# A change to a kernel

A Trainium2 kernel in raw Bass. Each change is traced through the code before it is run; then its result is given, and at the end why.

## The inputs

From the reference program:

~~~python
kernel_name = 'mk_vit_tower_postln_d2_tok_img256_r4_8ef08d'
~~~

The reference program's inputs, by name, type and shape:

~~~text
x: float32 [64, 1, 84, 84]
L0_tok_W: float32 [7, 64]
L0_tok_b: float32 [64]
L0_attn_Q: float32 [64, 64]
L0_attn_K: float32 [64, 64]
L0_attn_V: float32 [64, 64]
L0_ffn_Wr: float32 [64, 8]
L0_ffn_br: float32 [8]
L0_ffn_W1: float32 [8, 64, 64]
L0_ffn_b1: float32 [8, 64]
L0_ffn_g1: float32 [8, 64]
L0_ffn_be1: float32 [8, 64]
L0_ffn_m1: float32 [8, 64]
L0_ffn_v1: float32 [8, 64]
L0_ffn_W2: float32 [8, 64, 64]
L0_ffn_b2: float32 [8, 64]
L0_ffn_g2: float32 [8, 64]
L0_ffn_be2: float32 [8, 64]
L0_ffn_m2: float32 [8, 64]
L0_ffn_v2: float32 [8, 64]
L0_ffn_Wo: float32 [8, 64, 64]
L0_ffn_bo: float32 [8, 64]
L1_attn_E: float32 [64, 256]
L1_attn_Dx: float32 [256, 64]
L1_attn_Dy: float32 [256, 64]
L1_ffn_W_gat: float32 [64, 16]
L1_ffn_att_src: float32 [4, 4]
L1_ffn_att_dst: float32 [4, 4]
L1_ffn_b_gat: float32 [16]
L1_ffn_ln_gamma: float32 [16]
L1_ffn_ln_beta: float32 [16]
L1_ffn_W1: float32 [4, 64, 128]
L1_ffn_b1: float32 [4, 128]
L1_ffn_W2: float32 [4, 128, 64]
L1_ffn_b2: float32 [4, 64]
L1_ffn_edge_index: int32 [2, 262144]
~~~

## The kernel

This version passes the check below. Parts that the changes do not touch are left out, as marked.

~~~python
from contextlib import ExitStack
import numpy as np
import concourse.bass as bass
from concourse import mybir
ALU = mybir.AluOpType
ACT = mybir.ActivationFunctionType
F32 = mybir.dt.float32
BF16 = mybir.dt.bfloat16
I32 = mybir.dt.int32
AX_X = mybir.AxisListType.X
B, IMG = 64, 84
T, D = 64, 64
NTOK = B * T
P = 128
NC = NTOK // P
TILE = 512
NT = NTOK // TILE
CPT = TILE // P
NG = NT // 2
# ... lines 20 to 23 left out
HEADS = 4
# ... lines 25 to 28 left out
FAR = NTOK - 1
# ... lines 30 to 43 left out
PART = 256
# ... lines 45 to 97 left out
class Steps:
    def __init__(self, eng, sem, base=0):
        self.eng, self.sem, self.base, self.n = eng, sem, base, 0
    def then(self, ins):
        self.mark(ins)
        self.wait()
    def wait(self):
        self.eng.wait_ge(self.sem, self.base + self.n)
    def close(self, per):
        assert self.n < per
        self.wait()
        self.eng.sem_inc(self.sem, per - self.n)
    def mark(self, ins):
        ins.then_inc(self.sem, 1)
        self.n += 1
        return self.n
# ... lines 114 to 118 left out
    st.sb = lambda name, shape, dt=F32: st.enter_context(nc.sbuf_tensor(name, shape, dt))
# ... lines 120 to 122 left out
    G.semaphores.append(nc.alloc_semaphore(name=name))
# ... lines 124 to 128 left out
    G.semaphores = []
LG = 4
LC = NC // LG
class LayerNorm:
# ... lines 133 to 147 left out
    def add_squares(self, dve):
        self.steps = Steps(dve, self.own)
        for g in range(LG):
            c = slice(g * LC, (g + 1) * LC)
            dve.wait_ge(self.squared, g + 1)
            ins = dve.tensor_reduce(self.sum[:, c], self.sq[:, c, :], AX_X, ALU.add)
            self.steps.mark(ins)
    def sum_ready_for_act(self, dve):
        self.steps.wait()
        dve.sem_inc(self.sum_ready, 1)
    def scale(self, dve):
        dve.wait_ge(self.std_ready, 1)
        self.steps.then(dve.reciprocal(self.inv[:, :], self.std[:, :]))
        for g in range(LG):
            c = slice(g * LC, (g + 1) * LC)
            dve.tensor_tensor(self.out[:, c, :], self.x[:, c, :],
                              self.inv[:, c].unsqueeze(2).to_broadcast([P, LC, D]),
                              ALU.mult).then_inc(self.normed, 1)
    def squares(self, act):
        for g in range(LG):
            c = slice(g * LC, (g + 1) * LC)
# ... lines 169 to 176 left out
def centre(dve, own, x, total, shape):
    own.then(dve.tensor_reduce(total, x, AX_X, ALU.add))
    own.then(dve.scalar_tensor_tensor(out=x, in0=total.unsqueeze(len(shape) - 1).to_broadcast(shape), scalar=-1.0 / D,
                                      in1=x, op0=ALU.mult, op1=ALU.add))
def rows_of(u):
    return slice(u * D, (u + 1) * D)
def chunks_of(g, u):
    return slice(g * GC + u, (g + 1) * GC, 2)
class ToFeatures:
# ... lines 186 to 210 left out
    def wait(self, eng):
        eng.wait_ge(self.kept_act, NG // 2)
        eng.wait_ge(self.kept_dve, NG // 2)
def tokens_and_counts(nc, G, A):
    with stage(nc, G) as st:
        X = st.sb("images", [IMG, B, IMG])
# ... lines 217 to 228 left out
        e_i = spare[:, 0:4 * EW].bitcast(I32).rearrange("p (s w) -> p s w", s=2)
        srcf, dstf, tmp = (spare[:, (4 + 2 * i) * EW:(6 + 2 * i) * EW].bitcast(F32) for i in range(3))
        bin_i, loc_i = (spare[:, (10 + 2 * i) * EW:(12 + 2 * i) * EW].bitcast(I32) for i in range(2))
# ... lines 232 to 240 left out
        r_i = st.sb("rounds_tmp", [P, 1], I32)
# ... lines 242 to 258 left out
        with nc.Block() as block:
# ... lines 260 to 270 left out
            def _(act):
# ... lines 272 to 292 left out
                for j in range(8):
                    act.wait_ge(h_mm, j + 1)
                    act.activation(G.hT[:, :].rearrange("d (r j) -> d r j", j=8)[:, :, j],
                                   G.bank[1 + j % 7][:, 0:NTOK // 16], ACT.Identity, bias=bias[:, 0:1]
# ... lines 297 to 306 left out
            def _(pe):
# ... lines 308 to 321 left out
                def embed(j):
                    if j == 7:
                        pe.wait_ge(h_act, 1)
                    for v in range(NOP):
                        y = Y[:, v, :, :].rearrange("w (r u b) i -> w u r (b i)", u=2, b=2)
                        for u in range(2):
                            ins = pe.matmul(G.bank[1 + j % 7][rows_of(u), 0:NTOK // 16], Wj[:, j * NOP + v, :],
# ... lines 329 to 358 left out
            def _(dve):
# ... lines 360 to 363 left out
                o.then(dve.tensor_scalar(tmp[:, :], srcf[:, :], float(FAR), None, ALU.is_lt))
# ... lines 365 to 372 left out
                o.then(dve.scalar_tensor_tensor(out=tmp[:, :], in0=dstf[:, :], scalar=float(NTOK), in1=tmp[:, :],
                                                op0=ALU.is_lt, op1=ALU.mult))
                dve.tensor_reduce(near_n[:, :], tmp[:, :], AX_X, ALU.add).then_inc(near_s, 1)
                o.then(dve.scalar_tensor_tensor(out=srcf[:, :], in0=bin_i[:, :], scalar=float(NTOK), in1=srcf[:, :],
# ... lines 377 to 386 left out
                def one_hots(q):
                    for half_of, at in ((hi, 0), (lo, 64)):
                        x = half_of[:, q * W:(q + 1) * W].rearrange("p (b i) -> p b i", i=RUN)
                        for v in range(64):
                            ins = dve.tensor_scalar(hot[q % 2][:, :, at + v, :], x, float(v), None, ALU.is_equal)
# ... lines 392 to 398 left out
                o.wait()
# ... lines 400 to 402 left out
                o.wait()
# ... lines 404 to 410 left out
                o.then(dve.tensor_scalar(left_max[:, :], left_max[:, :], 0.0, None, ALU.is_ge))
# ... lines 412 to 429 left out
def scatter_last_batch(G, A, pool, scat, rounds):
    m, n = batch_rounds(G, pool)
    for j in rounds:
        with pool.If(m - n * RB > j - RB):
            scatter_round(G, A, pool, j, scat)
def wait_for_scatter(G, pool, scat, rounds):
    m, n = batch_rounds(G, pool)
    for j in rounds:
        with pool.If(m - n * RB > j - RB):
            if j == rounds[-1]:
                pool.wait_ge(scat, 256 * len(rounds))
            else:
                with pool.If(m - n * RB < j + 2 - RB):
                    pool.wait_ge(scat, 256 * (j - rounds[0] + 1))
def attention0_and_sort(nc, G, A):
    with stage(nc, G) as st:
# ... lines 446 to 451 left out
        Z = st.sb("z", [P, NTOK // 2])
# ... lines 453 to 471 left out
        iota = st.sb("bins_iota", [P, P], BF16)
# ... lines 473 to 479 left out
        k_i = st.sb("key_i", [P, SORTED], I32)
        full_i = st.sb("bin_raw_i", [P, SORTED], I32)
        bin_i = st.sb("bin_i", [P, SORTED], I32)
        loc_i = st.sb("loc_i", [P, SORTED], I32)
        pad = st.sb("pad_f", [P, SORTED])
        pad_i = st.sb("pad_i", [P, SORTED], I32)
# ... lines 486 to 490 left out
        rank_i = st.sb("rank_i", [P, SORTED], I32)
# ... lines 492 to 495 left out
        p_i = st.sb("parts_i", [P, 1], I32)
        iota_s, c_in, none_s, none_in = st.sem("iota_s"), st.sem("later_in"), st.sem("empty_ready"), st.sem("emptied")
# ... lines 498 to 506 left out
        with nc.Block() as block:
            @block.gpsimd
            def _(pool):
                pool.iota(iota[:, :], [[1, P]], base=0, channel_multiplier=0,
                          allow_small_or_imprecise_dtypes=True).then_inc(iota_s, 1)
                pool.wait_ge(none_in, 16)
                m, n = batch_rounds(G, pool)
                with pool.Fori(0, n) as b:
                    pool.wait_ge(idx_s, b + 1)
                    pool.sem_inc(seen, 1)
                    with pool.If(n - b > 1):
# ... lines 518 to 539 left out
            def _(pe):
# ... lines 541 to 552 left out
                for g in range(NG):
                    pe.wait_ge(z_act, g + 1)
                    for i in range(CPT):
                        c = slice((g * CPT + i) * P, (g * CPT + i + 1) * P)
# ... lines 557 to 562 left out
                for g in range(NG):
                    pe.wait_ge(s_max, (g + 1) * GC)
                    for i in range(CPT):
                        c = slice((g * CPT + i) * P, (g * CPT + i + 1) * P)
# ... lines 567 to 572 left out
                pe.wait_ge(hv_act, NT)
# ... lines 574 to 579 left out
                with pe.Fori(0, n) as b:
# ... lines 581 to 586 left out
                    for js in ASKED:
                        with pe.If(m - b * RB > js[0]):
# ... lines 589 to 595 left out
                    for js in ASKED:
                        with pe.If(m - b * RB > js[0]):
                            total_rounds(js)
                    with pe.If(n - b > 1):
# ... lines 600 to 604 left out
                for k in range(NT):
# ... lines 606 to 611 left out
                for k in range(4):
                    pe.wait_ge(t_act, NT)
# ... lines 614 to 620 left out
            def _(act):
# ... lines 622 to 636 left out
                for k in range(NT):
# ... lines 638 to 643 left out
            def _(dve):
# ... lines 645 to 652 left out
                f0.wait()
                dve.wait_ge(iota_s, 1)
                m, n = batch_rounds(G, dve)
                wide = dve.value_load(G.wide[0:1, 0:1], min_val=0, max_val=1)
                def rounds_of(o, b, work):
                    for j in range(ALWAYS):
                        work(j)
                    o.wait()
                    dve.sem_inc(seen_dve, 1)
                    for js in ASKED:
                        at, j = o.n, js[0]
                        with dve.If(m - b * RB > j):
                            for i in js:
                                work(i)
                            o.wait()
                            dve.sem_inc(seen_dve, 1)
                        with dve.If(m - b * RB < j + 1):
                            dve.wait_ge(o.sem, o.base + at)
                            dve.sem_inc(o.sem, o.n - at)
                def sort_batch(o, b):
# ... lines 673 to 683 left out
                    for is_wide, keys in ((0, cand), (1, both)):
                        at = o.n
                        with dve.If(wide > 0) if is_wide else dve.If(wide < 1):
                            rounds_of(o, b, sort_round(keys))
                        with dve.If(wide < 1) if is_wide else dve.If(wide > 0):
                            dve.wait_ge(o.sem, o.base + at)
                            dve.sem_inc(o.sem, o.n - at)
                    o.wait()
# ... lines 692 to 708 left out
                with dve.Fori(0, n) as b:
# ... lines 710 to 716 left out
                    o.then(dve.tensor_copy(bin_b[:, :, :], full_i[:, :].unsqueeze(2).to_broadcast([P, SORTED, 2])))
                    dve.sem_inc(seen_dve, 1)
                    def one_hots(j):
                        c = slice(16 * j, 16 * j + 16)
                        o.then(dve.tensor_tensor(
                            hot[:, c, :].rearrange("p t (b i) -> p t b i", i=2),
                            iota[:, :].rearrange("p (b i) -> p b i", i=2).unsqueeze(1).to_broadcast([P, 16, P // 2, 2]),
                            bin_b[:, c, :].unsqueeze(2).to_broadcast([P, 16, P // 2, 2]), ALU.is_equal))
# ... lines 725 to 728 left out
                    for js in ASKED:
                        here = o.n
                        with dve.If(m - b * RB > js[0]):
# ... lines 732 to 734 left out
                        with dve.If(m - b * RB < js[0] + 1):
                            dve.wait_ge(own, o.base + here)
                            dve.sem_inc(own, len(js))
                            dve.sem_inc(hot_s, len(js))
                    o.wait()
# ... lines 740 to 744 left out
                    o.mark(dve.tensor_tensor(cont[:, 1:SORTED], bin_f[:, 1:SORTED], bin_f[:, 0:SORTED - 1],
                                             ALU.is_equal))
                    o.then(dve.tensor_scalar(k_i[:, :], k_i[:, :], NTOK - 1, None, ALU.bitwise_and))
# ... lines 748 to 756 left out
                    def look_up(j):
                        o.wait()
# ... lines 759 to 764 left out
                    o.wait()
# ... lines 766 to 770 left out
                    at = o.n
                    with dve.If(n - b > 1):
                        sort_batch(o, b + 1)
                        dve.sem_inc(seen_dve, 1)
                    with dve.If(n - b < 2):
                        dve.wait_ge(own, o.base + at)
                        dve.sem_inc(own, o.n - at)
# ... lines 778 to 786 left out
                f.then(dve.tensor_scalar(tmax[:, :], tmx[:, :], float(PART), 1.0, ALU.min, ALU.max))
# ... lines 788 to 798 left out
                for k in range(4):
                    c = slice(8 * k, 8 * k + 8)
                    dve.wait_ge(o_mm, k + 1)
                    oa.then(dve.tensor_tensor(R[:, c, :], G.bank[k][:, :].rearrange("p (c d) -> p c d", d=D),
                                             rinv[:, c].unsqueeze(2).to_broadcast([P, 8, D]), ALU.mult))
# ... lines 804 to 806 left out
class Experts0Weights:
# ... lines 808 to 849 left out
    def constants(self, dve):
# ... lines 851 to 857 left out
        centre(dve, o, self.bo[:, :].unsqueeze(1), self.bo_sum[:, :], [EXP0, 1, D])
    def fold(self, dve, ident):
# ... lines 860 to 875 left out
        o.wait()
def experts0(nc, G, A):
    w = G.e0
    with stage(nc, G) as st:
# ... lines 880 to 901 left out
        G.middle_written = st.sem("slots_written_1")
# ... lines 903 to 905 left out
        with nc.Block() as block:
# ... lines 907 to 993 left out
            def residual(dve, g):
                dve.wait_ge(o_mm, g + 1)
                c = slice(g * GC, (g + 1) * GC)
# ... lines 997 to 1001 left out
            def _(dve):
                o = Steps(dve, own)
                o.then(dve.tensor_reduce(feat[:, 0, :], G.hT[:, :].rearrange("d (b f) -> d f b", f=T), AX_X, ALU.add))
# ... lines 1005 to 1012 left out
                dve.tensor_reduce(gm[:, :], logits, AX_X, ALU.max, negate=True).then_inc(neg_s, 1)
# ... lines 1014 to 1020 left out
                def gated(n, u):
                    g, q = n // NPAIR, n % NPAIR
                    dve.wait_ge(l2_mm, 2 * n + u + 1)
                    dve.scalar_tensor_tensor(
                        out=H2w[:, g % 2, u, q, :].rearrange("p (b f) -> p b f", f=T),
                        in0=G.bank[4 + u][:, :].rearrange("p (b f) -> p b f", f=T), scalar=w.par["low2"][:, u, q:q + 1],
                        in1=wrep[:, u, q, :].unsqueeze(1).to_broadcast([P, TILE // T, T]), op0=ALU.max, op1=ALU.mult
                        ).then_inc(gw_s, 1)
                for n in range(N):
# ... lines 1030 to 1034 left out
                    if g == 0:
                        c = slice(q * GC, (q + 1) * GC)
                        dve.wait_ge(bias_mm, 1)
                        dve.tensor_tensor(G.tm[:, c, :], G.tm[:, c, :], bias.unsqueeze(1).to_broadcast([P, GC, D]),
# ... lines 1039 to 1053 left out
def sort_list(G, dve, o, rounds, seen=None):
    for j in rounds:
        top = G.sorted[:, 8 * j:8 * j + 8]
# ... lines 1057 to 1062 left out
def read_list(G, dve, o):
    o.then(dve.tensor_copy(G.key_i[:, :], G.sorted[:, :]))
    o.mark(dve.tensor_scalar(G.place_i[:, :], G.key_i[:, :], 13, None, ALU.arith_shift_right))
    o.then(dve.tensor_scalar(G.src_i[:, :], G.key_i[:, :], NTOK - 1, None, ALU.bitwise_and))
# ... lines 1067 to 1069 left out
def attention1(nc, G, A):
    with stage(nc, G) as st:
# ... lines 1072 to 1076 left out
        X = st.sb("state_x", [P, NH2, NTOK])
        CH = [NC, P]
        u = st.sb("step_sums", CH)
        first = st.sb("step_is_first", CH)
# ... lines 1081 to 1095 left out
        att = st.sb("gat_att", [P, 2, HEADS * EXP1])
        wa = st.sb("gat_w_att", [P, 2, HEADS * EXP1])
        w_in, wg_s, tab_mm, tab_s = (st.sem("gat_weights_in"), st.sem("gat_w_ready"), st.sem("table_mm"),
                                     st.sem("table_kept"))
        G.table_out = st.sem("table_out")
# ... lines 1101 to 1115 left out
        with nc.Block() as block:
# ... lines 1117 to 1125 left out
            def _(sp):
# ... lines 1127 to 1133 left out
                for i, n in enumerate((A["L1_ffn_att_src"], A["L1_ffn_att_dst"])):
                    sp.dma_start(att[:, i, :], n.rearrange("(o h) e -> o (h e)", o=1).to_broadcast([P, 16])
# ... lines 1136 to 1139 left out
                sp.dma_start(A["table"].rearrange("(c p) f -> p c f", p=P), G.tab[:, :, :]).then_inc(G.table_out, 16)
            @block.tensor
            def _(pe):
# ... lines 1143 to 1164 left out
                def spread(k):
                    for i in range(CPT):
                        c = k * CPT + i
                        ins = pe.matmul(G.bank[2 * (k % 2) + i // 2][:, (i % 2) * 2 * P:(i % 2 + 1) * 2 * P],
                                        G.ident[0:NC, c:c + 1].to_broadcast([NC, P]),
                                        rates[:, :, :].rearrange("c r t -> c (r t)"), start=True, stop=True)
                    ins.then_inc(spread_mm, 1)
                spread(0)
                spread(1)
                for k in range(NT):
# ... lines 1175 to 1177 left out
                    for i in range(CPT):
                        c = slice((k * CPT + i) * P, (k * CPT + i + 1) * P)
# ... lines 1180 to 1183 left out
                    if k + 2 < NT:
                        spread(k + 2)
# ... lines 1186 to 1193 left out
                for k in range(NG):
                    ta.wait_group(pe, k)
                    for g in range(NH2):
                        for u in range(2):
                            n, r = 4 * k + 2 * g + u, rows_of(u)
                            if n == 4:
                                ta.wait(pe)
# ... lines 1201 to 1216 left out
                th.wait(pe)
# ... lines 1218 to 1224 left out
            def _(act):
                for n in range(2 * NT):
# ... lines 1227 to 1240 left out
            def _(dve):
# ... lines 1242 to 1246 left out
                for g in range(LG):
                    c = slice(g * LC, (g + 1) * LC)
                    dve.tensor_tensor(lnv[:, c, :], G.tm[:, c, :], v_rate[:, c].unsqueeze(2).to_broadcast([P, LC, D]),
# ... lines 1250 to 1253 left out
                o.then(dve.tensor_tensor(wa[:, :, :], att[:, :, :], Wg[:, 0:16].unsqueeze(1).to_broadcast([P, 2, 16]),
                                         ALU.mult))
                dve.tensor_reduce(Wg[:, 16:24], wa[:, :, :].rearrange("d s (h e) -> d (s h) e", e=EXP1), AX_X,
# ... lines 1257 to 1259 left out
                o.mark(dve.memset(first[:, :], 1.0))
                o.wait()
                o.then(dve.memset(first[:, ::T], 0.0))
# ... lines 1263 to 1266 left out
                o.then(dve.tensor_tensor_scan(peak[:, :], first[:, :], u[:, :], 0.0, ALU.mult, ALU.max))
                o.then(dve.tensor_scalar(small[:, :], peak[:, :], L1_EPS, DECAY / L1_EPS - 1.0, ALU.is_lt, ALU.mult))
                o.mark(dve.tensor_copy(by_image(gain, 1, 5), by_image(small, 0, 4)))
                o.mark(dve.scalar_tensor_tensor(out=by_image(gain, 5, T), in0=by_image(peak, 0, T - 5), scalar=0.0,
                                                in1=by_image(small, 4, T - 1), op0=ALU.is_equal, op1=ALU.mult))
                o.mark(dve.memset(gain[:, ::T], -1.0))
                o.wait()
# ... lines 1274 to 1279 left out
                o.wait()
                o.then(dve.tensor_scalar(total[:, :], total[:, :], L1_EPS, None, ALU.max))
                o.then(dve.reciprocal(rates[:, 0, :], total[:, :]))
                o.then(dve.scalar_tensor_tensor(out=rates[:, 1, :], in0=rates[:, 0, :], scalar=DECAY, in1=first[:, :],
                                                op0=ALU.mult, op1=ALU.mult))
                dve.sem_inc(rate_s, 1)
                def mask(k):
                    dve.wait_ge(st_mm, k + 1)
                    dve.tensor_tensor(SM[:, k * CPT:(k + 1) * CPT, :],
                                      G.bank[4 + k % 4][:, :].rearrange("p (c t) -> p c t", t=P),
                                      decay[:, :].unsqueeze(1).to_broadcast([P, CPT, P]), ALU.mult).then_inc(sm_s, 1)
                for k in range(NT):
                    dve.wait_ge(spread_mm, k + 1)
                    for h in range(2):
# ... lines 1294 to 1299 left out
                        o.wait()
# ... lines 1301 to 1304 left out
                    o.wait()
# ... lines 1306 to 1308 left out
                mask(NT - 1)
# ... lines 1310 to 1314 left out
                for n in range(2 * NT):
# ... lines 1316 to 1320 left out
                lna.steps.wait()
# ... lines 1322 to 1332 left out
                lnw.steps.wait()
# ... lines 1334 to 1337 left out
                for g in range(LG):
                    c = slice(g * LC, (g + 1) * LC)
# ... lines 1340 to 1343 left out
                for odd in range(2):
                    dve.wait_ge(tab_mm, 1)
                    dve.tensor_copy(G.tab[:, odd::2, :], G.bank[4 + odd][:, 0:NC // 2 * ROW].rearrange(
                        "p (c f) -> p c f", f=ROW)).then_inc(tab_s, 1)
def graph_fill(nc, G, A):
    with stage(nc, G) as st:
        slot = st.sb("fill_slot", [P, 8])
        full = st.sb("fill_full", [P, 8])
        f_i = st.sb("fill_full_i", [P, 8], I32)
        s_i = st.sb("fill_slot_i", [P, 8], I32)
        bin_i = st.sb("fill_bin", [P, 8], I32)
        idx = st.sb("fill_index", [P, 8], I32)
        minus = st.sb("fill_value", [P, 8])
        own, idx_s, out_s, iota_s = (st.sem("fill_dve_steps"), st.sem("fill_index_ready"), st.sem("fill_written"),
# ... lines 1358 to 1360 left out
        with nc.Block() as block:
            @block.gpsimd
            def _(pool):
                pool.iota(s_i[:, :], [[1, 8]], base=0, channel_multiplier=0).then_inc(iota_s, 1)
                pool.iota(bin_i[:, :], [[0, 8]], base=0, channel_multiplier=1).then_inc(iota_s, 1)
                n = pool.value_load(G.passes[0:1, 0:1], min_val=1, max_val=NEDGE // PART)
                with pool.If(n > 1):
                    with pool.Fori(0, (n - 1) * per) as i:
# ... lines 1369 to 1376 left out
            @block.vector
            def _(dve):
                dve.wait_ge(iota_s, 2)
                o = Steps(dve, own)
                o.mark(dve.memset(minus[:, :], -1.0))
                o.mark(dve.tensor_scalar(bin_i[:, :], bin_i[:, :], BIN_BITS, None, ALU.logical_shift_left))
                o.then(dve.tensor_copy(slot[:, :], s_i[:, :]))
                o.then(dve.tensor_scalar(slot[:, :], slot[:, :], float(PART), None, ALU.add))
                start, PER = o.n, 16
                n = dve.value_load(G.passes[0:1, 0:1], min_val=1, max_val=NEDGE // PART)
                with dve.If(n > 1):
                    with dve.Fori(0, (n - 1) * per) as i:
                        r = Steps(dve, own, i * PER + start)
                        r.then(dve.tensor_scalar(full[:, :], slot[:, :], G.n_bin[:, 0:1], None, ALU.is_lt))
                        r.mark(dve.tensor_copy(f_i[:, :], full[:, :]))
                        r.then(dve.tensor_copy(s_i[:, :], slot[:, :]))
                        r.mark(dve.tensor_scalar(f_i[:, :], f_i[:, :], BIN_BITS + 8, None, ALU.logical_shift_left))
                        r.then(dve.tensor_tensor(s_i[:, :], s_i[:, :], bin_i[:, :], ALU.bitwise_or))
                        r.then(dve.tensor_tensor(idx[:, :], s_i[:, :], f_i[:, :], ALU.bitwise_or))
                        dve.sem_inc(idx_s, 1)
                        r.then(dve.tensor_scalar(slot[:, :], slot[:, :], 8.0, None, ALU.add))
                        dve.wait_ge(done, i + 1)
                        r.close(PER)
def graph_and_experts(nc, G, A):
    with stage(nc, G) as st:
        sb, sem = st.sb, st.sem
        W1 = sb("e1_w1", [P, EXP1, HID1])
        b1 = sb("e1_b1", [HID1, EXP1])
        W2 = sb("e1_w2", [HID1, EXP1, D])
        b2 = sb("e1_b2", [P, EXP1 * D])
        W2s, b2s = sb("e1_w2_sum", [HID1, EXP1]), sb("e1_b2_sum", [P, EXP1])
# ... lines 1408 to 1415 stand in the diff
        cont = sb("same_as_before", [P, PART])
        contb = sb("same_as_after", [P, PART])
        mc = sb("before_penalty", [P, PART])
        mb = sb("after_penalty", [P, PART])
        endf = sb("segment_end", [P, NC])
        have = sb("node_has_edges", [P, NC])
        no = sb("no_edges_penalty", [P, NC])
        end_i = sb("segment_end_i", [P, NC], I32)
        Gt = G.gathered
        AS = sb("edge_src", [P, HEADS, PART])
        AD = sb("edge_dst", [P, HEADS, PART])
        MF = sb("edge_max", [P, HEADS, PART])
# ... lines 1428 to 1434 stand in the diff
        N = sb("node_rows", [P, NC, ROW])
        m_run = sb("node_max", [P, NC, HEADS])
        m_new = sb("node_max_new", [P, NC, HEADS])
        den = sb("node_den", [P, NC, HEADS])
        agg = sb("node_agg", [P, NC, 16])
        lr = [sb(f"node_lrelu{i}", [P, NC, HEADS]) for i in range(3)]
        zz = sb("node_z", [P, 3, NC, HEADS])
        t16 = sb("node_t16", [P, NC, 16])
        gp = {n: sb("gat_" + n, [P, 16]) for n in ("bias", "gamma", "beta")}
        before = sb("expert_before", [P, 16])
        s1, s2, s3 = sb("gate_s1", [P, NC]), sb("gate_s2", [P, NC]), sb("gate_s3", [P, NC])
        sc, ex, rk = sb("gate_scores", [P, NC, EXP1]), sb("gate_exp", [P, NC, EXP1]), sb("gate_rank", [P, NC, EXP1])
        p1, p2 = sb("gate_pairs", [P, NC, EXP1, EXP1]), sb("gate_pairs2", [P, NC, EXP1, EXP1])
        list_ready = sem("list_ready")
        par_in, iota_s, own0, own = sem("gat_params_in"), sem("list_iotas"), sem("graph_dve_setup"), sem("graph_dve_steps")
        list_free, list_in, sort_s = sem("list_free"), sem("list_in"), sem("list_sorting")
        gat, seen, seen_dve = sem("rows_gathered"), sem("pool_seen"), sem("dve_seen")
        dif_s, w_s, rows_s, rows_out, ends_in = (sem("exponents_ready"), sem("weights_ready"), sem("segment_rows_ready"),
                                                 sem("segment_rows_out"), sem("node_rows_in"))
        nd_s, ne_s = sem("rescale_exponents"), sem("rescales_ready")
        sq_a, sq_b, std_a, std_b, ex_a, ex_b = (sem("gate_centred"), sem("gate_squared"), sem("gate_var"),
                                                sem("gate_std"), sem("gate_logits"), sem("gate_exps"))
        PER, RPP = 512, PART // 8 * 2 + 8
        fold = PART // 16
        def per_node(x, n):
            return x.unsqueeze(3).to_broadcast([P, NC, HEADS, n])
        def passes(eng):
            return eng.value_load(G.passes[0:1, 0:1], min_val=1, max_val=NEDGE // PART)
        with nc.Block() as block:
            @block.sync
            def _(sp):
                sp.wait_ge(G.table_out, 16)
                sp.dma_start(G.far[:, :], A["table"][FAR:FAR + 1, :].to_broadcast([P, ROW])).then_inc(far_in, 16)
                for u in range(2):
                    sp.dma_start(W1[rows_of(u), :, :], A["L1_ffn_W1"].rearrange("e d h -> d e h")).then_inc(e_in, 16)
                sp.dma_start(b1[:, :], A["L1_ffn_b1T"]).then_inc(e_in, 16)
                sp.dma_start(W2[:, :, :], A["L1_ffn_W2"].rearrange("e h d -> h e d")).then_inc(e_in, 16)
                sp.dma_start(b2[:, :], A["L1_ffn_b2"].rearrange("(o e) d -> o (e d)", o=1).to_broadcast([P, EXP1 * D])
                             ).then_inc(e_in, 16)
                for n, a in (("bias", A["L1_ffn_b_gat"]), ("gamma", A["L1_ffn_ln_gamma"]), ("beta", A["L1_ffn_ln_beta"])):
                    sp.dma_start(gp[n][:, :], a.rearrange("(o f) -> o f", o=1).to_broadcast([P, 16])).then_inc(par_in, 16)
                sp.dma_start(before[:, :], A["c_before"]).then_inc(par_in, 16)
                n = passes(sp)
                with sp.Fori(0, n) as k:
                    with sp.If(k > 0):
                        sp.wait_ge(list_free, k)
                        load_list(G, A, sp, k, list_in)
                    sp.wait_ge(rows_s, k + 1)
# ... lines 1483 to 1489 stand in the diff
                pool.wait_ge(G.table_out, 16)
                pool.sem_inc(seen, 1)
                with pool.Fori(0, n) as k:
                    pool.wait_ge(list_ready, k + 1)
                    pool.sem_inc(seen, 1)
                    for g in range(fold):
                        with pool.If(m + k * fold > g):
                            for j in range(16 * g, 16 * g + 16):
                                pool.indirect_dma_start(Gt[:, j, :], None, A["table"],
                                                        bass.IndirectOffsetOnAxis(ap=G.src_i[:, j:j + 1], axis=0)
                                                        ).then_inc(gat, 16)
                    pool.wait_ge(rows_out, 16 * k + 16)
                    pool.sem_inc(seen, 1)
                    for c in range(NC):
                        pool.indirect_dma_start(N[:, c, :], None, A["ends"],
                                                bass.IndirectOffsetOnAxis(ap=end_i[:, c:c + 1], axis=0)
                                                ).then_inc(ends_in, 16)
            @block.tensor
            def _(pe):
                pe.wait_ge(e_in, 80)
                def layer1(n):
                    g, e = n // EXP1, n % EXP1
                    for u in range(2):
                        r = rows_of(u)
                        if n >= 3:
                            pe.wait_ge(gelu_s, 2 * (n - 3) + u + 1)
                        pe.matmul(G.bank[2 * (n % 3) + u][:, :], W1[r, e, :], G.hT[r, g * TILE:(g + 1) * TILE], start=True,
                                  stop=True).then_inc(l1_mm, 1)
                def layer2(g):
                    if g == 0:
                        pe.wait_ge(w2_s, 4)
# ... lines 1521 to 1535 left out
            def keep_experts(dve, n):
                dve.wait_ge(l2_mm, n + 1)
                dve.tensor_tensor(G.xo[:, 2 * n:2 * n + 2, :], G.bank[6 + n % 2][:, :].rearrange("p (c f) -> p c f", c=2),
                                  b2[:, :].unsqueeze(1).to_broadcast([P, 2, EXP1 * D]), ALU.add).then_inc(x_s, 1)
            @block.scalar
            def _(act):
                act.wait_ge(nd_s, 1)
                act.activation(zz[:, 0:2, :, :], zz[:, 0:2, :, :], ACT.Exp).then_inc(ne_s, 1)
                act.wait_ge(e_in, 80)
                for n in range(NG * EXP1):
                    g, e = n // EXP1, n % EXP1
                    for u in range(2):
                        act.wait_ge(l1_mm, 2 * n + u + 1)
                        if g >= 1 and e == 0:
                            act.wait_ge(l2_mm, CPT * g)
                        act.activation(HH[:, u, e, :], G.bank[2 * (n % 3) + u][:, :], ACT.Gelu, bias=b1[:, e:e + 1]
                                       ).then_inc(gelu_s, 1)
                n = passes(act)
                with act.Fori(0, n) as k:
                    act.wait_ge(dif_s, k + 1)
                    act.activation(Wt[:, :, :], Wt[:, :, :], ACT.Exp).then_inc(w_s, 1)
                    act.wait_ge(nd_s, k + 2)
                    act.activation(zz[:, 0:2, :, :], zz[:, 0:2, :, :], ACT.Exp).then_inc(ne_s, 1)
                act.wait_ge(sq_a, 1)
                act.activation(t16[:, :, :], agg[:, :, :], ACT.Square).then_inc(sq_b, 1)
                act.wait_ge(std_a, 1)
                act.activation(s3[:, :], s2[:, :], ACT.Sqrt, bias=G.ln_eps[:, 0:1], scale=1.0 / 16).then_inc(std_b, 1)
                act.wait_ge(ex_a, 1)
                act.activation(ex[:, :, :], sc[:, :, :], ACT.Exp).then_inc(ex_b, 1)
            @block.vector
            def _(dve):
                o = Steps(dve, own0)
                dve.sem_inc(list_ready, 1)
                dve.sem_inc(sort_s, RPP)
                dve.wait_ge(e_in, 80)
                w = Steps(dve, w2_s)
# ... lines 1572 to 1578 stand in the diff
                o.mark(dve.memset(N[:, :, 16:20], 1.0))
                o.mark(dve.tensor_copy(N[:, :, 0:16], G.tab[:, :, 0:16]))
                o.mark(dve.tensor_copy(N[:, :, 20:24], G.tab[:, :, 16:20]))
                o.mark(dve.tensor_copy(den[:, :, :], G.n_far[:, :].unsqueeze(2).to_broadcast([P, NC, HEADS])))
                dve.wait_ge(far_in, 16)
                o.mark(dve.tensor_tensor(agg[:, :, :], G.n_far[:, :].unsqueeze(2).to_broadcast([P, NC, 16]),
                                         G.far[:, 0:16].unsqueeze(1).to_broadcast([P, NC, 16]), ALU.mult))
                o.then(dve.tensor_scalar(s1[:, :], G.n_far[:, :], 0.0, -BIG, ALU.is_equal, ALU.mult))
                o.then(dve.tensor_tensor(m_run[:, :, :], s1[:, :].unsqueeze(2).to_broadcast([P, NC, HEADS]),
                                         G.far[:, 16:20].unsqueeze(1).to_broadcast([P, NC, HEADS]), ALU.add))
                def merge(f, step):
                    f.then(dve.tensor_tensor(m_new[:, :, :], m_run[:, :, :], N[:, :, 20:24], ALU.max))
                    for i, m in enumerate((m_run[:, :, :], N[:, :, 20:24], m_new[:, :, :])):
                        f.mark(dve.tensor_tensor(lr[i][:, :, :], m, G.tab[:, :, 20:24], ALU.add))
                    f.wait()
                    for i in range(3):
                        f.mark(dve.scalar_tensor_tensor(out=lr[i][:, :, :], in0=lr[i][:, :, :], scalar=0.2,
                                                        in1=lr[i][:, :, :], op0=ALU.mult, op1=ALU.max))
                    f.wait()
                    for i in range(2):
                        f.mark(dve.tensor_tensor(zz[:, i, :, :], lr[i][:, :, :], lr[2][:, :, :], ALU.subtract))
                    f.wait()
                    dve.sem_inc(nd_s, 1)
                    f.then(dve.tensor_copy(m_run[:, :, :], m_new[:, :, :]))
                    dve.wait_ge(ne_s, step + 1)
                    f.mark(dve.tensor_tensor(den[:, :, :], den[:, :, :], zz[:, 0, :, :], ALU.mult))
                    f.mark(dve.tensor_tensor(lr[0][:, :, :], N[:, :, 16:20], zz[:, 1, :, :], ALU.mult))
                    f.mark(dve.tensor_tensor(agg[:, :, :].rearrange("p c (h e) -> p c h e", e=4),
                                             agg[:, :, :].rearrange("p c (h e) -> p c h e", e=4),
                                             per_node(zz[:, 0, :, :], 4), ALU.mult))
                    f.then(dve.tensor_tensor(t16[:, :, :].rearrange("p c (h e) -> p c h e", e=4),
                                             N[:, :, 0:16].rearrange("p c (h e) -> p c h e", e=4),
                                             per_node(zz[:, 1, :, :], 4), ALU.mult))
# ... lines 1612 to 1624 stand in the diff
                        sort_list(G, dve, r, range(PART // 8), seen_dve)
                        read_list(G, dve, r)
                        r.close(RPP)
                        dve.sem_inc(list_ready, 1)
                    f.then(dve.tensor_copy(loc[:, :], G.place_i[:, :]))
                    f.mark(dve.tensor_tensor(cont[:, 1:PART], loc[:, 1:PART], loc[:, 0:PART - 1], ALU.is_equal))
# ... lines 1631 to 1654 stand in the diff
                        f.mark(dve.tensor_tensor_scan(MF[:, h, :], mc[:, :], src_score[:, h, :], -BIG, ALU.add, ALU.max))
                        f.mark(dve.tensor_tensor_scan(MB[:, h, ::-1], mb[:, ::-1], src_score[:, h, ::-1], -BIG, ALU.add,
                                                      ALU.max))
                    f.wait()
                    f.then(dve.tensor_tensor(MF[:, :, :], MF[:, :, :], MB[:, :, :], ALU.max))
                    dve.wait_ge(x_s, 2 * NT)
                    f.mark(dve.tensor_copy(R[:, :, 20:24].rearrange("p n h -> p h n"), MF[:, :, :]))
                    f.mark(dve.tensor_tensor(AS[:, :, :], src_score, AD[:, :, :], ALU.add))
                    f.then(dve.tensor_tensor(MB[:, :, :], MF[:, :, :], AD[:, :, :], ALU.add))
                    f.mark(dve.scalar_tensor_tensor(out=AS[:, :, :], in0=AS[:, :, :], scalar=0.2, in1=AS[:, :, :],
                                                    op0=ALU.mult, op1=ALU.max))
                    f.then(dve.scalar_tensor_tensor(out=MB[:, :, :], in0=MB[:, :, :], scalar=0.2, in1=MB[:, :, :],
                                                    op0=ALU.mult, op1=ALU.max))
                    f.then(dve.tensor_tensor(Wt[:, :, :], AS[:, :, :], MB[:, :, :], ALU.subtract))
                    dve.sem_inc(dif_s, 1)
                    dve.wait_ge(w_s, k + 1)
                    for h in range(HEADS):
                        f.mark(dve.tensor_tensor(MSG[:, 4 * h:4 * h + 4, :],
                                                 Gt[:, :, 4 * h:4 * h + 4].rearrange("p n f -> p f n"),
                                                 Wt[:, h:h + 1, :].to_broadcast([P, 4, PART]), ALU.mult))
                    f.wait()
                    for q in range(16):
                        f.mark(dve.tensor_tensor_scan(R[:, :, q], cont[:, :], MSG[:, q, :], 0.0, ALU.mult, ALU.add))
                    for h in range(HEADS):
                        f.mark(dve.tensor_tensor_scan(R[:, :, 16 + h], cont[:, :], Wt[:, h, :], 0.0, ALU.mult,
                                                      ALU.add))
                    f.wait()
                    dve.sem_inc(rows_s, 1)
                    dve.wait_ge(ends_in, k * (16 * NC) + 16 * NC)
                    f.then(dve.tensor_tensor(N[:, :, :], N[:, :, :], have[:, :].unsqueeze(2).to_broadcast([P, NC, ROW]),
                                             ALU.mult))
                    f.then(dve.tensor_tensor(N[:, :, 20:24], N[:, :, 20:24],
                                             no[:, :].unsqueeze(2).to_broadcast([P, NC, HEADS]), ALU.add))
# ... lines 1688 to 1693 stand in the diff
                o.then(dve.reciprocal(den[:, :, :], den[:, :, :]))
                o.then(dve.tensor_tensor(agg[:, :, :].rearrange("p c (h e) -> p c h e", e=4),
                                         agg[:, :, :].rearrange("p c (h e) -> p c h e", e=4),
                                         per_node(den[:, :, :], 4), ALU.mult))
                o.then(dve.tensor_tensor(agg[:, :, :], agg[:, :, :], gp["bias"][:, :].unsqueeze(1).to_broadcast(b16),
                                         ALU.add))
                o.then(dve.tensor_reduce(s1[:, :], agg[:, :, :], AX_X, ALU.add))
                o.then(dve.scalar_tensor_tensor(out=agg[:, :, :], in0=s1[:, :].unsqueeze(2).to_broadcast(b16),
                                                scalar=-1.0 / 16, in1=agg[:, :, :], op0=ALU.mult, op1=ALU.add))
                dve.sem_inc(sq_a, 1)
                dve.wait_ge(sq_b, 1)
                o.then(dve.tensor_reduce(s2[:, :], t16[:, :, :], AX_X, ALU.add))
                dve.sem_inc(std_a, 1)
                dve.wait_ge(std_b, 1)
                o.then(dve.reciprocal(s1[:, :], s3[:, :]))
                o.then(dve.tensor_tensor(agg[:, :, :], agg[:, :, :], s1[:, :].unsqueeze(2).to_broadcast(b16), ALU.mult))
                o.then(dve.tensor_tensor(agg[:, :, :], agg[:, :, :], gp["gamma"][:, :].unsqueeze(1).to_broadcast(b16),
                                         ALU.mult))
                o.then(dve.tensor_tensor(agg[:, :, :], agg[:, :, :], gp["beta"][:, :].unsqueeze(1).to_broadcast(b16),
                                         ALU.add))
                o.then(dve.tensor_reduce(sc[:, :, :], agg[:, :, :].rearrange("p c (h e) -> p c e h", e=4), AX_X,
                                         ALU.add))
                o.then(dve.tensor_scalar(sc[:, :, :], sc[:, :, :], 1.0 / HEADS, None, ALU.mult))
                other = sc[:, :, :].unsqueeze(2).to_broadcast([P, NC, EXP1, EXP1])
                mine = sc[:, :, :].unsqueeze(3).to_broadcast([P, NC, EXP1, EXP1])
                o.mark(dve.tensor_tensor(p1[:, :, :, :], other, mine, ALU.is_gt))
                o.mark(dve.tensor_tensor(p2[:, :, :, :], other, mine, ALU.is_equal))
                o.then(dve.tensor_reduce(s1[:, :], sc[:, :, :], AX_X, ALU.max))
                o.mark(dve.tensor_tensor(p2[:, :, :, :].rearrange("p c e f -> p c (e f)"),
                                         p2[:, :, :, :].rearrange("p c e f -> p c (e f)"),
                                         before[:, :].unsqueeze(1).to_broadcast(b16), ALU.mult))
                o.then(dve.tensor_tensor(sc[:, :, :], sc[:, :, :], s1[:, :].unsqueeze(2).to_broadcast([P, NC, EXP1]),
# ... lines 1726 to 1728 left out
                o.then(dve.tensor_reduce(rk[:, :, :], p1[:, :, :, :], AX_X, ALU.add))
# ... lines 1730 to 1732 left out
                o.then(dve.tensor_reduce(s2[:, :], ex[:, :, :], AX_X, ALU.add))
                o.then(dve.reciprocal(s2[:, :], s2[:, :]))
                o.then(dve.tensor_tensor(G.gates[:, :, :], ex[:, :, :],
                                         s2[:, :].unsqueeze(2).to_broadcast([P, NC, EXP1]), ALU.mult))
def combine(nc, G, A):
    with stage(nc, G) as st:
# ... lines 1739 to 1743 left out
        def mix(eng, o, g):
            c = slice(g * LC, (g + 1) * LC)
            for e in range(EXP1):
                gate = G.gates[:, c, e:e + 1].to_broadcast([P, LC, D])
# ... lines 1748 to 1773 left out
def program(nc, A):
    A["slots"] = nc.dram_tensor("bin_slots", [NSLOT, 1], F32).ap()
    A["table"] = nc.dram_tensor("node_table", [NTOK, ROW], F32).ap()
    A["ends"] = nc.dram_tensor("segment_table", [P * PART, ROW], F32).ap()
    G = Shared()
    with stage(nc, G) as st:
        G.bank = [st.enter_context(nc.psum_tensor(f"bank{i}", [P, TILE], F32)) for i in range(8)]
        G.hT = st.sb("h_features", [P, NTOK // 2])
        G.ident = st.sb("ident", [P, P])
        G.ln_eps = st.sb("ln_eps", [P, 1])
        G.rounds = st.sb("sort_rounds", [P, 1], I32)
        G.wide = st.sb("keys_are_left", [P, 1], I32)
        G.batches = st.sb("sort_batches", [P, 1], I32)
        G.slot_key = st.sb("slot_key", [P, SORTED])
        G.slot_idx = st.sb("slot_index", [P, SORTED], I32)
        G.passes = st.sb("graph_passes", [P, 1], I32)
        G.groups = st.sb("first_groups", [P, 1], I32)
        G.n_bin = st.sb("n_bin", [P, 1])
        G.n_far = st.sb("n_far", [P, NC])
        G.mean_sq = st.sb("mean_square_of_tokens", [P, NC])
        G.keys = st.sb("edge_keys_then_tokens", [P, CAND + EW])
        G.tm = G.keys[:, 0:NC * D].rearrange("p (c d) -> p c d", d=D)
        tokens_and_counts(nc, G, A)
        G.raw = st.sb("list_raw", [P, PART])
        G.sorted = st.sb("list_sorted", [P, PART])
        G.key_i = st.sb("list_key_i", [P, PART], I32)
        G.place_i = st.sb("list_place_i", [P, PART], I32)
        G.src_i = st.sb("list_src_i", [P, PART], I32)
        G.e0 = Experts0Weights(st)
# ... lines 1803 to 1805 left out
        G.gathered = st.sb("gathered", [P, PART, ROW])
        G.tab = st.sb("node_rows_own", [P, NC, ROW])
        attention1(nc, G, A)
        graph_fill(nc, G, A)
        G.far = st.sb("far_row", [P, ROW])
        G.gates = st.sb("gates", [P, NC, EXP1])
        G.xo = st.sb("expert_out", [P, NC, EXP1 * D])
# ... lines 1813 to 1846 left out
~~~

## The check

Each version is built for the chip and then run in the instruction-level simulator with its race detector on. The run must end, and the outputs must be finite and agree with the reference within bounds. A version can fail by a data race, a semaphore race, a deadlock, NaN or inf, wrong values, a read of memory that it has not written, or a refusal by the build. The simulator fills memory that was never written with NaN and refuses most reads of bytes that still belong to an earlier tile.

## Change 1, to the kernel above

~~~diff
--- before.py
+++ after.py
@@ -1408,8 +1408,7 @@
         e_in, far_in = sem("e1_weights_in"), sem("far_row_in")
         w2_s = sem("e1_out_weights_centred")
         l1_mm, gelu_s, l2_mm, x_s = sem("e1_l1_mm"), sem("e1_gelu"), sem("e1_l2_mm"), sem("e1_out_kept")
-        thr_i = sb("node_thresholds_i", [P, NC], I32)
-        thr = sb("node_thresholds", [P, NC])
+        nodes_i = sb("nodes_i", [P, NC], I32)
         row_i = sb("list_row_i", [P, NC], I32)
         rowf = sb("list_row", [P, NC])
         loc = sb("list_node", [P, PART])
@@ -1428,7 +1427,14 @@
         MB = sb("edge_max_back", [P, HEADS, PART])
         Wt = sb("edge_weight", [P, HEADS, PART])
         MSG = sb("edge_msg", [P, 16, PART])
-        ge = MSG[:, :, :].rearrange("p f n -> p (f n)").bitcast(BF16).rearrange("p (c n) -> p c n", c=NC)
+        spread = sb("dst_score_by_node", [P, PART // 2, NC])
+        at_node = MSG[:, :, :].rearrange("p f n -> p (f n)").bitcast(BF16).rearrange("p (n c) -> p n c", c=NC)
+        halves = spread[:, :, :].rearrange("p n c -> p (n c)").bitcast(BF16)[:, 0:PART // 2 * NC].rearrange(
+            "p (n c) -> p n c", c=NC)
+        loc_b = sb("list_node_twice", [P, PART, 2], BF16)
+        nodes = sb("nodes_bf16", [P, NC], BF16)
+        counted = sb("node_edges", [P, NC])
+        ones_c = sb("ones_by_node", [P, NC])
         R = sb("segment_rows", [P, PART, ROW])
         HH = R[:, :, :].rearrange("p n f -> p (n f)")[:, 0:2 * EXP1 * TILE].rearrange("p (u e t) -> p u e t", u=2,
                                                                                       e=EXP1)
@@ -1483,7 +1489,7 @@
                     sp.dma_start(A["ends"].rearrange("(p s) f -> p s f", p=P), R[:, :, :]).then_inc(rows_out, 16)
             @block.gpsimd
             def _(pool):
-                pool.iota(thr_i[:, :], [[2 * NTOK, NC]], base=0, channel_multiplier=0).then_inc(iota_s, 1)
+                pool.iota(nodes_i[:, :], [[1, NC]], base=0, channel_multiplier=0).then_inc(iota_s, 1)
                 pool.iota(row_i[:, :], [[0, NC]], base=0, channel_multiplier=PART).then_inc(iota_s, 1)
                 n = passes(pool)
                 m = pool.value_load(G.groups[0:1, 0:1], min_val=1, max_val=fold)
@@ -1572,7 +1578,8 @@
                 centre(dve, w, W2[:, :, :], W2s[:, :], [HID1, EXP1, D])
                 centre(dve, w, b2[:, :].rearrange("p (e d) -> p e d", d=D), b2s[:, :], [P, EXP1, D])
                 dve.wait_ge(iota_s, 2)
-                o.mark(dve.tensor_copy(thr[:, :], thr_i[:, :]))
+                o.mark(dve.tensor_copy(nodes[:, :], nodes_i[:, :]))
+                o.mark(dve.memset(ones_c[:, :], 1.0))
                 o.mark(dve.tensor_copy(rowf[:, :], row_i[:, :]))
                 o.mark(dve.memset(cont[:, 0:1], 0.0))
                 o.mark(dve.memset(contb[:, PART - 1:PART], 0.0))
@@ -1612,13 +1619,11 @@
                     f.mark(dve.tensor_tensor(den[:, :, :], den[:, :, :], lr[0][:, :, :], ALU.add))
                     f.then(dve.tensor_tensor(agg[:, :, :], agg[:, :, :], t16[:, :, :], ALU.add))
                 merge(o, 0)
-                for n in range(2 * NT):
-                    keep_experts(dve, n)
                 n = passes(dve)
                 m = dve.value_load(G.groups[0:1, 0:1], min_val=1, max_val=fold)
-                with dve.Fori(0, n) as k:
+                def one_pass(k, first):
                     f = Steps(dve, own, k * PER)
-                    with dve.If(k > 0):
+                    if not first:
                         r = Steps(dve, sort_s, k * RPP)
                         dve.wait_ge(list_in, 16 * k)
                         dve.sem_inc(seen_dve, 1)
@@ -1631,24 +1636,33 @@
                     f.then(dve.tensor_tensor(contb[:, 0:PART - 1], loc[:, 0:PART - 1], loc[:, 1:PART], ALU.is_equal))
                     f.mark(dve.tensor_scalar(mc[:, :], cont[:, :], 1.0, BIG, ALU.subtract, ALU.mult))
                     f.mark(dve.tensor_scalar(mb[:, :], contb[:, :], 1.0, BIG, ALU.subtract, ALU.mult))
-                    f.then(dve.tensor_tensor(ge[:, :, :], G.sorted[:, :].unsqueeze(1).to_broadcast([P, NC, PART]),
-                                             thr[:, :].unsqueeze(2).to_broadcast([P, NC, PART]), ALU.is_ge))
-                    f.then(dve.tensor_reduce(endf[:, :], ge[:, :, :], AX_X, ALU.add))
-                    f.mark(dve.tensor_tensor(have[:, 0:NC - 1], endf[:, 0:NC - 1], endf[:, 1:NC], ALU.is_gt))
-                    f.then(dve.tensor_scalar(have[:, NC - 1:NC], endf[:, NC - 1:NC], 0.0, None, ALU.is_gt))
+                    f.then(dve.tensor_copy(loc_b[:, :, :], loc[:, :].unsqueeze(2).to_broadcast([P, PART, 2])))
+                    f.then(dve.tensor_tensor(
+                        at_node[:, :, :].rearrange("p n (c i) -> p n c i", i=2),
+                        nodes[:, :].rearrange("p (c i) -> p c i", i=2).unsqueeze(1).to_broadcast([P, PART, NC // 2, 2]),
+                        loc_b[:, :, :].unsqueeze(2).to_broadcast([P, PART, NC // 2, 2]), ALU.is_equal))
+                    n_left = PART // 2
+                    f.then(dve.tensor_tensor(halves[:, :, :], at_node[:, 0:n_left, :], at_node[:, n_left:PART, :], ALU.add))
+                    while n_left > 1:
+                        n_left //= 2
+                        f.then(dve.tensor_tensor(halves[:, 0:n_left, :], halves[:, 0:n_left, :],
+                                                 halves[:, n_left:2 * n_left, :], ALU.add))
+                    f.then(dve.tensor_copy(counted[:, :], halves[:, 0, :]))
+                    f.mark(dve.tensor_scalar(have[:, :], counted[:, :], 0.0, None, ALU.is_gt))
+                    f.then(dve.tensor_tensor_scan(endf[:, ::-1], ones_c[:, :], counted[:, ::-1], 0.0, ALU.mult, ALU.add))
                     f.mark(dve.tensor_scalar(no[:, :], have[:, :], 1.0, BIG, ALU.subtract, ALU.mult))
                     f.then(dve.tensor_scalar(endf[:, :], endf[:, :], 1.0, 1.0, ALU.max, ALU.subtract))
                     f.then(dve.tensor_tensor(endf[:, :], endf[:, :], rowf[:, :], ALU.add))
                     f.then(dve.tensor_copy(end_i[:, :], endf[:, :]))
-                    f.then(dve.memset(AD[:, :, :], 0.0))
-                    for c in range(NC):
-                        own_score = (Wt, MB)[c % 2]
-                        for h in range(HEADS):
-                            f.mark(dve.tensor_scalar(own_score[:, h, :], loc[:, :], float(c),
-                                                     G.tab[:, c, 20 + h:21 + h], ALU.is_equal, ALU.mult))
-                        f.wait()
-                        f.mark(dve.tensor_tensor(AD[:, :, :], AD[:, :, :], own_score[:, :, :], ALU.add))
-                    f.wait()
+                    for h in range(HEADS):
+                        for i in range(2):
+                            at = slice(i * PART // 2, (i + 1) * PART // 2)
+                            f.then(dve.tensor_tensor(spread[:, :, :], at_node[:, at, :], G.tab[:, :, 20 + h].unsqueeze(1)
+                                                     .to_broadcast([P, PART // 2, NC]), ALU.mult))
+                            f.then(dve.tensor_reduce(AD[:, h, at], spread[:, :, :], AX_X, ALU.add))
+                    if first:
+                        for i in range(2 * NT):
+                            keep_experts(dve, i)
                     dve.wait_ge(gat, m * 256 + k * (16 * PART))
                     src_score = Gt[:, :, 16:20].rearrange("p n h -> p h n")
                     for h in range(HEADS):
@@ -1688,6 +1702,9 @@
                     merge(f, k + 1)
                     dve.sem_inc(list_free, 1)
                     f.close(PER)
+                one_pass(0, True)
+                with dve.Fori(1, n) as k:
+                    one_pass(k, False)
                 dve.wait_ge(par_in, 64)
                 b16 = [P, NC, 16]
                 o.then(dve.tensor_scalar(den[:, :, :], den[:, :, :], 1e-16, None, ALU.add))
~~~

### Trace

1. The hunks, in order.
 - Allocations: `thr_i` and `thr` go, `nodes_i` [128,32] int32 comes.
 - The view `ge` over `MSG` becomes `at_node`. New are `spread` [128,128,32] fp32, its bf16 view `halves`, `loc_b`, `nodes`, `counted` and `ones_c`.
 - Pool: the first iota writes `nodes_i` with step 1, still incrementing `iota_s`.
 - DVE setup: `nodes` and `ones_c` are written under `own0`.
 - `keep_experts` moves from before the passes into pass 0. The `Fori(0, n)` with `If(k > 0)` becomes a Python function taking `first`.
 - Inside a pass: the end-of-segment count and the `AD` lookup are rewritten, touching `MSG`, `spread`, `counted`, `have`, `endf`, `AD`.
 - Tail: `one_pass(0, True)`, then `Fori(1, n)`.

2. Sizes. NTOK = 4096 gives NC = 32; NT = 8. `MSG` holds 16*256 fp32 = 16384 bytes = 8192 bf16 = 256*32, so `at_node` [P,256,32] fills it exactly. `spread` has 128*32 = 4096 fp32, or 8192 bf16. `[:, 0:4096]` viewed with c=32 gives 128 rows, the size of `halves`. Net growth is 16384 + 1024 (`loc_b`) + 64 + 128 + 128 - 128 = 17600 bytes per partition. `CAND`, `EW` and the `Experts0Weights` tensors are not printed, so the total cannot be formed. Visible large pieces are `xo` 32 KiB, `gathered` 24 KiB, `R` 24 KiB, `MSG` 16 KiB, five score tiles 20 KiB, `hT` 8 KiB and the token part of `keys` 8 KiB: 132 KiB plus small tiles. The Trainium skill's SBUF page gives about 208 KiB usable, which leaves room on what is visible.

3. First reads of new names. `nodes_i` is written by the iota before `dve.wait_ge(iota_s, 2)`, and both iotas still increment. `nodes` and `ones_c` are marked on `o`. Does a wait cover them before the pass? The later `o.then(...)` for `s1` waits for the full `o.n`, so yes. `loc_b` is written by an `f.then`, and `loc` was closed by an `f.then` before that. No gap remains.

4. One-hot operands. Output `[P,256,16,2]`; `nodes` as `[P,1→256,16,2]`; `loc_b` as `[P,256,1→16,2]`. That is one partition dim and three free dims. All are bf16 in SBUF starting at partition 0, so the two-input quadrant condition does not arise. `loc` is the key shifted right by 13, which matches the old thresholds `2 * NTOK` = 8192. Values -1..31 are exact in bf16; an empty key of -1 gives -1 and matches no node, while the old `is_ge` also excluded it.

5. Tree. The first add sets `halves[0:128]` from rows 0..127 and 128..255. The `while` loop takes n_left 128→64, 64→32, ... 2→1: seven further adds, each behind `f.then`. At the 64 step the output equals in0's addresses and in1 is rows 64..127, disjoint. Can bf16 lose a count? The DVE computes in fp32 and rounds on write; the largest sum is 256, and integers up to 256 are exact in bf16. `counted` is a copy of row 0. These are elementwise adds with two inputs, not a reduction into bf16; the reductions into `AD` go to fp32.

6. Suffix scan. With in0 = 1 and in1 reversed, step 0 writes `endf[31] = counted[31]`, and the last writes `endf[0]` = sum of all. The old `endf[c]` counted keys at or above 8192*c, the same number. `have` = count > 0 equals the old `endf[c] > endf[c+1]`. A reversed scan also appears for `MB[:, h, ::-1]`. `have` is only marked, but the following `then` waits for it before `no` reads it.

7. `AD` lookup. For h = 0, i = 0: `spread` = `at_node[0:128]` * `tab[:, :, 20]` broadcast over 128 rows, then a reduction over 32 nodes into `AD[:, 0, 0:128]`. For h = 3, i = 1: rows 128..255, column 23. Every element of the 4*256 is written, so the removed memset is not needed. Sums have at most one nonzero term, so precision is kept. `spread` overwrites `halves` only after `counted` was read and waited for. Each reduction is waited for before the next multiply. Does anyone rewrite `MSG` before the last lookup? Its next printed writer comes after `dve.wait_ge(w_s, k + 1)`, later in DVE order and behind the waits.

8. `keep_experts`. It supplies `x_s` 16 times in total, before `dve.wait_ge(x_s, 2 * NT)` = 16 and before `R` is written, so the `HH` alias in `R` stays protected. Could the move close a cycle? PE and ACT may stall on banks 6 and 7 until DVE reaches it. From PE and ACT, DVE before it needs only `ne_s` 1, which ACT gives at its very start. ACT then runs the gelus and only afterwards waits on `dif_s` 1, which follows `keep_experts` on DVE. Gathers wait on `list_ready` 1, given at DVE start. No cycle forms.

9. Semaphores over passes. Pass 0: base 0, `f.close(512)` leaves `own` = 512. The count per pass shrinks from over 160 lookup increments to 16, so `n < 512` holds. Pass 1: base k*PER = 512, `r` base 72 matching the initial `sem_inc(sort_s, 72)`, `list_in` 16, and `list_free` already 1 for SP's wait. In pass 0: gat = m*256, `w_s` 1, `ends_in` 512, `merge(f, 1)` waits `ne_s` 2; ACT waits `nd_s` k+2 = 2. For middle pass k, `gat` is m*256 + 4096k, as before. Last pass n-1: SP's loop, pool's loop and DVE's 1 + (n-1) trips agree.

10. One trip count. With n = 1, `dve.Fori(1, n)` is `Fori(1, 1)` and must run zero times. A body run once would wait on `list_in` 16 that SP never issues, a hang. `graph_fill` guards its loop with `If(n > 1)`, whose range `(n - 1) * per` could also be empty. Whether that guard is needed or merely saves work is not shown by any printed line, and the value of `G.passes` is not printed either. This stays a risk, not a finding.

11. Name capture: `i` replaces `n` in the expert loop, `n_left` is local, `m` in `merge` is local to it, and `first` is a Python bool. `k` = 0 makes plain integers of the `k` terms in all waits. Nothing is rebound wrongly.

12. Weighing. The arithmetic, aliases and semaphore totals all close. Remaining risks are the empty `Fori(1, n)` and 17 KiB of growth against an unprinted total. The riskiest new access is `spread` overwriting `halves`, closed by the `f.then` on the `counted` copy. The forecast is that the version passes.

Verdict before the run: it passes the check (chance of passing: 77 in 100).

### Result

The version deadlocked.

~~~text
DeadlockException: Deadlock detected!
simulate(): machine quiescent with 10 timeline(s) still parked — deadlock:
  The program has branches, so an instruction said to be still to come may never run.
  Core 0: DVE is stuck at I-10993 (EventSemaphore, just before kernel.py:1057): list_in (Sem201) is 0 and must be >= 16. SP I-9432 (DMACopy, kernel.py:1052) would have added 16, but SP has gone past it and it hasn't run.
  Core 0: PE is stuck at I-11655 (EventSemaphore, just after kernel.py:1534): barrier_Pool_Activation_PE_DVE_SP_release (Sem97) is 0 and must be >= 1. PL I-11662 (EventSemaphore, just before kernel.py:1765) would add 4, but comes 1 instruction after I-11661, where PL is stuck; 1 more instruction would add to it.
  Core 0: SP is stuck at I-11659 (EventSemaphore, just before kernel.py:1788): barrier_Pool_Activation_PE_DVE_SP_release (Sem97) is 0 and must be >= 1. PL I-11662 (EventSemaphore, just before kernel.py:1765) would add 4, but comes 1 instruction after I-11661, where PL is stuck; 1 more instruction would add to it.
  Core 
~~~

## Trying a fix

Step 10 named this fault: `list_in` (Sem201) at 0 against 16 is `16 * k` for k = 1, so `Fori(1, 1)` ran its body on DVE while SP passed its load unrun. The loop needs the `If(n > 1)` guard that `graph_fill` has.

~~~diff
--- before.py
+++ after.py
@@ -1704,6 +1704,7 @@
                     f.close(PER)
                 one_pass(0, True)
-                with dve.Fori(1, n) as k:
-                    one_pass(k, False)
+                with dve.If(n > 1):
+                    with dve.Fori(1, n) as k:
+                        one_pass(k, False)
                 dve.wait_ge(par_in, 64)
                 b16 = [P, NC, 16]
~~~

With n = 1 DVE now skips the extra pass, so no wait on `list_in` is left unmatched; with n = 2 or more the trips are unchanged. The tail reads no count of `own` or `sort_s`, so skipping the body needs no compensating increments. The guard adds no memory. What could still show is a race or wrong value in the new lookup or the tail, neither reached before the hang. The traced arithmetic closes, so a pass is likely. Chance of passing: 90 in 100.

The patched version passed the check.

The run confirms that the guard ends the hang, and the patch cures the fault; the patched version was not run on a chip. It gives up nothing of the change. With n = 1 the guarded loop is skipped, so the passes with k of 1 or more stay unproven. The forecast's "neither reached before the hang" is false for the lookup: pass 0 had already run it on DVE.

## Why change 1 failed

The deciding rule, that this loop enters its body even when start equals end, comes from the message together with the code. `min_val=1` in `passes` allows the count that empties the range. Before the change, `Fori(0, n)` with n at least 1 was never empty, and `If(k > 0)` protected the wait.

A chip running these instructions would likely hang too: the wait has no increment left to meet it, and the Trainium skill's page on debugging hangs names unsatisfiable semaphore waits as a usual cause.

The trace in hindsight. Step 10 reached the exact place and the exact consequence, "a hang", then left it as a risk because no printed line was taken to show whether the guard is needed. Step 9 had already declared that the trips of SP, Pool and DVE agree, which for n = 1 holds only if `Fori(1, 1)` runs zero times. Step 12 repeated this by saying that the semaphore totals all close.

The printed evidence leaned the other way. `graph_fill` wraps `Fori(0, (n - 1) * per)` in `If(n > 1)` on both Pool and DVE, which a loop that skips an empty range would not need. Among the printed loops over the pass count, the diff introduces the only one whose range can be empty and which has no guard.

Step 2's list of large pieces, 132 KiB, omits the new 16 KiB `spread`; with it those pieces make 148 KiB, and the build did not fail for space. The patched version passed with the lines of pass 0 unchanged, which supports steps 3 to 8.

To carry over. For any runtime `Fori`, and above all when a first trip is peeled off it, put the smallest allowed count into the range. If the range can be empty, the body still runs, so the loop needs an `If` guard, or a range that is never empty as before the change, unless that extra trip is harmless.
